# A change to a kernel

A Trainium2 kernel in Tile for eight cores. Each change is traced through the code before it is run; then its result is given, and at the end why.

## The inputs

From the reference program:

~~~python
kernel_name = 'mk_prb_d2_jaxref_r8_4bf721'
~~~

The reference program's inputs, by name, type and shape, before any split over the cores:

~~~text
L0_attn_x: bfloat16 [2, 1024, 512]
L0_attn_Wqkv: bfloat16 [512, 384]
L0_attn_bqkv: bfloat16 [384]
L0_attn_Wo: bfloat16 [128, 512]
L0_attn_bo: bfloat16 [512]
L0_ffn_W_res: bfloat16 [16, 512]
L0_ffn_W_pre: bfloat16 [4, 512]
L0_ffn_W_post: bfloat16 [4, 512]
L0_ffn_H_res_base: bfloat16 [4, 4]
L0_ffn_H_pre_base: bfloat16 [4]
L0_ffn_H_post_base: bfloat16 [4]
L0_ffn_gate: bfloat16 [1]
L0_ffn_W_branch: bfloat16 [128, 128]
L1_attn_Wq: bfloat16 [4096, 512]
L1_attn_Wk_down: bfloat16 [256, 512]
L1_attn_Wv_down: bfloat16 [256, 512]
L1_attn_Wk_up: bfloat16 [1024, 256]
L1_attn_Wv_up: bfloat16 [1024, 256]
L1_attn_Wo: bfloat16 [512, 4096]
L1_ffn_weight: bfloat16 [512, 512]
L1_ffn_lora_A: bfloat16 [8, 512, 16]
L1_ffn_lora_B: bfloat16 [8, 16, 512]
L1_ffn_gw1: bfloat16 [32, 512]
L1_ffn_gb1: bfloat16 [32]
L1_ffn_ln_gamma: bfloat16 [32]
L1_ffn_ln_beta: bfloat16 [32]
L1_ffn_gw2: bfloat16 [8, 32]
L1_ffn_gb2: bfloat16 [8]
~~~

## The kernel

This version passes the check below. Parts that the changes do not touch are left out, as marked.

~~~python
import ml_dtypes
import numpy as np
import concourse.bass as bass
from concourse import mybir
AL = mybir.AluOpType
AF = mybir.ActivationFunctionType
X = mybir.AxisListType.X
F32 = mybir.dt.float32
F16 = mybir.dt.float16
BF = mybir.dt.bfloat16
G8 = [list(range(8))]
ALL = ("core_a", "core_b", "hbm")
OUT_GROUPS = [(0, (7, 6, 5, 4)), (0, (3, 2, 1, 0)), (1, (7, 6, 5, 4)), (1, (3, 2)), (1, (1, 0))]
def input_shard_spec():
    return {
        "L0_attn_x": (None, ALL, None),
        "L1_attn_Wq": (ALL, None),
        "L1_attn_Wk_up": (ALL, None),
        "L1_attn_Wv_up": (ALL, None),
        "L1_attn_Wo": (None, ALL),
    }
def kernel(tc, ins, outs):
    nc = tc.nc
    V, A, G, PE, SP = nc.vector, nc.scalar, nc.gpsimd, nc.tensor, nc.sync
    out = outs[0]
    pid = SP.partition_id()
    eye = np.eye(128, dtype=np.float32)
    c_eye = nc.inline_tensor(eye, name="c_eye")
    c_idh = nc.inline_tensor(eye.astype(np.float16), name="c_idh")
    c_idb = nc.inline_tensor(eye.astype(ml_dtypes.bfloat16), name="c_idb")
    c_mask = nc.inline_tensor(np.triu(np.full((128, 128), -1e30, np.float32), 1).astype(ml_dtypes.bfloat16), name="c_mask")
    c_sel = nc.inline_tensor(np.repeat(np.eye(8, dtype=np.float32)[:, None, :], 128, axis=1), name="c_sel")
    with tc.tile_pool(name="w", bufs=1) as wp, tc.tile_pool(name="wk", bufs=2) as wk, \
            tc.tile_pool(name="ps", bufs=1, space=bass.MemoryType.PSUM) as ps:
        def psS(shape, dt, name):
            return ps.tile(shape, dt, name=name, tag="S", bufs=2)
        def psT(shape, dt, name):
            return ps.tile(shape, dt, name=name, tag="T", bufs=2)
        def psO(shape, dt, name):
            return ps.tile(shape, dt, name=name, tag="O", bufs=1)
        def psR(shape, dt, name):
            return ps.tile(shape, dt, name=name, tag="R", bufs=1)
        xt = wp.tile([128, 2, 512], BF, name="xt")
        idb = wp.tile([128, 128], BF, name="idb")
        idh = wp.tile([128, 128], F16, name="idh")
        w24 = wp.tile([24, 512], BF, name="w24")
        b24 = wp.tile([128, 24], BF, name="b24")
        SP.dma_start(out=xt[:, 0, :], in_=ins["L0_attn_x"][0, :, :])
        A.dma_start(out=idb[:], in_=c_idb[:, :])
        SP.dma_start(out=xt[:, 1, :], in_=ins["L0_attn_x"][1, :, :])
        G.dma_start(out=w24[0:16, :], in_=ins["L0_ffn_W_res"][:, :])
# ... lines 52 to 55 left out
        SP.dma_start(out=b24[:, 20:24], in_=ins["L0_ffn_H_post_base"][:].partition_broadcast(128))
        SP.dma_start(out=idh[:], in_=c_idh[:, :])
        wqkv = wp.tile([128, 4, 384], BF, name="wqkv")
        SP.dma_start(out=wqkv[:], in_=ins["L0_attn_Wqkv"][:, :].rearrange("(c p) n -> p c n", p=128))
        bqkv = wp.tile([128, 3], BF, name="bqkv")
        SP.dma_start(out=bqkv[:], in_=ins["L0_attn_bqkv"][:].rearrange("(t p) -> p t", p=128))
        gate = wp.tile([128, 1], BF, name="gate")
        SP.dma_start(out=gate[:], in_=ins["L0_ffn_gate"][:].partition_broadcast(128))
        wbr = wp.tile([128, 128], BF, name="wbr")
        SP.dma_start(out=wbr[:], in_=ins["L0_ffn_W_branch"][:, :])
        wo0 = wp.tile([128, 512], BF, name="wo0")
        SP.dma_start(out=wo0[:], in_=ins["L0_attn_Wo"][:, :])
        bo0 = wp.tile([1, 512], BF, name="bo0")
        SP.dma_start(out=bo0[:], in_=ins["L0_attn_bo"][:].unsqueeze(0))
        ident = wp.tile([128, 128], F32, name="ident")
        SP.dma_start(out=ident[:], in_=c_eye[:, :])
        nat = wp.tile([128, 16, 512], BF, name="nat", tag="big1")
# ... lines 73 to 76 left out
        wkun = wp.tile([128, 256], BF, name="wkun")
        SP.dma_start(out=wkun[:], in_=ins["L1_attn_Wk_up"][:, :])
        wvun = wp.tile([128, 256], BF, name="wvun")
# ... lines 80 to 82 left out
        loA = wp.tile([128, 4, 8, 16], BF, name="loA")
        for cb in range(4):
            SP.dma_start(out=loA[:, cb, :, :], in_=ins["L1_ffn_lora_A"][:, cb * 128:(cb + 1) * 128, :].rearrange("e p r -> p e r"))
        loB = wp.tile([128, 512], BF, name="loB")
        SP.dma_start(out=loB[:], in_=ins["L1_ffn_lora_B"][:, :, :].rearrange("e r o -> (e r) o"))
        gw1n = wp.tile([32, 512], BF, name="gw1n")
        SP.dma_start(out=gw1n[:], in_=ins["L1_ffn_gw1"][:, :])
        gw2n = wp.tile([8, 32], BF, name="gw2n")
        SP.dma_start(out=gw2n[:], in_=ins["L1_ffn_gw2"][:, :])
        gv = wp.tile([128, 3, 32], BF, name="gv")
        for k, nm in enumerate(("gb1", "ln_gamma", "ln_beta")):
            SP.dma_start(out=gv[:, k, :], in_=ins["L1_ffn_" + nm][:].partition_broadcast(128))
        gb2 = wp.tile([128, 8], BF, name="gb2")
        SP.dma_start(out=gb2[:], in_=ins["L1_ffn_gb2"][:].partition_broadcast(128))
        maskb = wp.tile([128, 128], BF, name="maskb")
        SP.dma_start(out=maskb[:], in_=c_mask[:, :])
        sel = wp.tile([128, 8], F32, name="sel")
        SP.dma_start(out=sel[:], in_=c_sel[bass.ds(pid, 1), :, :].rearrange("o p e -> (o p) e"))
        mhalf = wp.tile([128, 4], F32, name="mhalf")
        G.memset(mhalf[:], -0.5)
        mone = wp.tile([128, 1], F32, name="mone")
        G.memset(mone[:], -1.0)
        oneb = wp.tile([128, 128], BF, name="oneb")
        G.memset(oneb[:], 1.0)
        warm = wp.tile([128, 1], F32, name="warm")
        A.activation(out=warm[:], in_=mone[:], func=AF.Exp)
        Rk = [wp.tile([128, 2, 4, 5], F32, name="Rk%d" % k) for k in range(2)]
        Uk = [wp.tile([128, 2, 4, 5], F32, name="Uk%d" % k) for k in range(2)]
        Sk = [wp.tile([128, 2, 4, 5], F32, name="Sk%d" % k) for k in range(2)]
# ... lines 112 to 114 left out
        w24T = wp.tile([128, 4, 24], BF, name="w24T")
        ptw = psT([128, 4, 24], BF, "ptw")
        for cb in range(4):
            PE.transpose(out=ptw[:, cb, :], in_=w24[:, cb * 128:(cb + 1) * 128], identity=idb[:24, :24])
        A.copy(out=w24T[:], in_=ptw[:])
        xbT = wp.tile([128, 4, 2, 128], BF, name="xbT")
        for b in range(2):
            pt = psS([128, 4, 128], BF, "pt")
            for cb in range(4):
                PE.transpose(out=pt[:, cb, :], in_=xt[:, b, cb * 128:(cb + 1) * 128], identity=idb[:])
            A.copy(out=xbT[:, :, b, :], in_=pt[:])
        lps = psR([128, 3, 24], F32, "lps")
        for cb in range(4):
            PE.matmul(lps[:, 2, :], lhsT=oneb[:], rhs=w24T[:, cb, :], start=(cb == 0), stop=(cb == 3))
        w1s = wp.tile([128, 24], F32, name="w1s")
        A.copy(out=w1s[:], in_=lps[:, 2, :])
# ... lines 131 to 133 left out
        st0 = wp.tile([128, 2, 6], F32, name="st0")
        mv0 = wp.tile([128, 2, 2], F32, name="mv0")
# ... lines 136 to 138 left out
        ve0 = wp.tile([128, 2, 2], F32, name="ve0")
        rq0 = wp.tile([128, 2, 2], F32, name="rq0")
        nm0 = wp.tile([128, 2], F32, name="nm0")
        EPSR = 1.1920929e-07
        V.tensor_scalar(out=ve0[:, 0, :], in0=mv0[:, :, 1], scalar1=1.0 + EPSR, scalar2=EPSR * 1e-5, op0=AL.mult, op1=AL.add)
        V.tensor_scalar(out=ve0[:, 1, :], in0=mv0[:, :, 1], scalar1=1e-5, scalar2=None, op0=AL.add)
        V.tensor_scalar(out=nm0[:], in0=mv0[:, :, 0], scalar1=-1.0, scalar2=None, op0=AL.mult)
        for k in range(2):
            G.tensor_tensor(out=rq0[:, k, :], in0=ve0[:, k, :], in1=mhalf[:, 0:2], op=AL.pow)
        lc = wp.tile([128, 2, 24], F32, name="lc")
        lg = wp.tile([128, 2, 24], F32, name="lg")
# ... lines 150 to 153 left out
        rm = wp.tile([128, 2, 4], F32, name="rm")
        V.tensor_reduce(out=rm[:], in_=lg[:, :, 0:16].rearrange("p b (i j) -> p b i j", i=4), axis=X, op=AL.max)
        Zc = wp.tile([128, 2, 4, 4], F32, name="Zc")
        V.tensor_tensor(out=Zc[:], in0=lg[:, :, 0:16].rearrange("p b (i j) -> p b i j", i=4),
                        in1=rm[:].unsqueeze(3).to_broadcast([128, 2, 4, 4]), op=AL.subtract)
        cm = wp.tile([128, 2, 4], F32, name="cm")
        V.tensor_reduce(out=cm[:], in_=Zc[:].rearrange("p b i j -> p b j i"), axis=X, op=AL.max)
        Zd = wp.tile([128, 2, 4, 4], F32, name="Zd")
        V.tensor_tensor(out=Zd[:], in0=Zc[:], in1=cm[:].unsqueeze(2).to_broadcast([128, 2, 4, 4]), op=AL.subtract)
        Zr = [wp.tile([128, 2, 4, 4], F32, name="Zr%d" % k) for k in range(2)]
        V.tensor_scalar(out=Zr[0][:], in0=Zd[:], scalar1=-6.0, scalar2=None, op0=AL.max)
        ZT = Zr[0][:].rearrange("p b i j -> p b j i")
        V.tensor_tensor(out=Zd[:, :, :, 0:3], in0=Zr[0][:, :, :, 0:3], in1=Zr[0][:, :, :, 1:4], op=AL.subtract)
        V.tensor_tensor(out=Zr[1][:, :, :, 0:3], in0=ZT[:, :, :, 0:3], in1=ZT[:, :, :, 1:4], op=AL.subtract)
        for b in range(2):
            A.activation(out=Uk[0][:, b, :, 0:4], in_=cm[:, b, :].unsqueeze(1).to_broadcast([128, 4, 4]), func=AF.Exp, scale=10.0)
        A.activation(out=Rk[0][:, :, :, 4], in_=Zr[0][:, :, :, 3], func=AF.Exp, scale=10.0)
        A.activation(out=Rk[0][:, :, :, 1:4], in_=Zd[:, :, :, 0:3], func=AF.Exp, scale=10.0)
        A.activation(out=Rk[1][:, :, :, 4], in_=ZT[:, :, :, 3], func=AF.Exp, scale=10.0)
        sk_ready = A.activation(out=Rk[1][:, :, :, 1:4], in_=Zr[1][:, :, :, 0:3], func=AF.Exp, scale=10.0)
        KT = wp.tile([128, 2, 4, 4], F32, name="KT")
        A.activation(out=KT[:], in_=ZT, func=AF.Exp, scale=10.0)
        gsig = wp.tile([128, 1], F32, name="gsig")
        g1 = wp.tile([128, 1], F32, name="g1")
        Pk = wp.tile([128, 2, 4, 4], F32, name="Pk")
        Pg = wp.tile([128, 2, 4, 4], F32, name="Pg")
        def half(k):
            for b in range(2):
                V.tensor_tensor_scan(out=Sk[k][:, b, :, :].rearrange("p r m -> p (r m)"), data0=Rk[k][:, b, :, :].rearrange("p r m -> p (r m)"),
                                     data1=Uk[k][:, b, :, :].rearrange("p r m -> p (r m)"), initial=0.0, op0=AL.mult, op1=AL.add)
            for b in range(2):
                V.reciprocal(out=Uk[1 - k][:, b, :, 0:4], in_=Sk[k][:, b, :, 4].unsqueeze(1).to_broadcast([128, 4, 4]))
# ... lines 186 to 189 left out
        xh = wp.tile([128, 2, 512], F16, name="xh")
        nmr0 = wp.tile([128, 2], F32, name="nmr0")
        G.tensor_tensor(out=nmr0[:], in0=nm0[:], in1=rq0[:, 1, :], op=AL.mult)
        xhT = wp.tile([128, 4, 2, 128], F16, name="xhT")
# ... lines 194 to 200 left out
        ge = wp.tile([128, 1], F32, name="ge")
        gneg = wp.tile([128, 1], F32, name="gneg")
        gab = wp.tile([128, 2], F32, name="gab")
        G.tensor_scalar(out=gab[:, 0:1], in0=gate[:], scalar1=0.0, scalar2=None, op0=AL.min)
        G.tensor_scalar(out=ge[:], in0=gate[:], scalar1=-1.0, scalar2=None, op0=AL.mult)
        G.tensor_scalar(out=gneg[:], in0=ge[:], scalar1=0.0, scalar2=None, op0=AL.min)
        G.tensor_tensor(out=gab[:, 1:2], in0=gab[:, 0:1], in1=gneg[:], op=AL.add)
        gex = wp.tile([128, 3], F32, name="gex")
        A.activation(out=gex[:, 0:2], in_=gab[:], func=AF.Exp)
        G.tensor_scalar(out=gex[:, 1:2], in0=gex[:, 1:2], scalar1=1.0, scalar2=None, op0=AL.add)
        A.activation(out=gex[:, 2:3], in_=gneg[:], func=AF.Exp)
        G.tensor_tensor(out=gex[:, 1:2], in0=gex[:, 1:2], in1=mone[:], op=AL.pow)
        G.tensor_tensor(out=gsig[:], in0=gex[:, 0:1], in1=gex[:, 1:2], op=AL.mult)
        G.tensor_tensor(out=g1[:], in0=gex[:, 2:3], in1=gex[:, 1:2], op=AL.mult)
        hl = lg[:, :, 16:24].rearrange("p b (k n) -> p b k n", k=2)
        hx = wp.tile([128, 2, 2], F32, name="hx")
        V.tensor_reduce(out=hx[:], in_=hl, axis=X, op=AL.max)
        hd = wp.tile([128, 2, 2, 4], F32, name="hd")
        G.tensor_tensor(out=hd[:], in0=hl, in1=hx[:].unsqueeze(3).to_broadcast([128, 2, 2, 4]), op=AL.subtract)
        he = wp.tile([128, 2, 2, 4], F32, name="he")
        A.activation(out=he[:], in_=hd[:], func=AF.Exp)
        hs = wp.tile([128, 2, 2, 2], F32, name="hs")
        G.tensor_tensor(out=hs[:], in0=he[:, :, :, 0:2], in1=he[:, :, :, 2:4], op=AL.add)
        G.tensor_tensor(out=hs[:, :, :, 0], in0=hs[:, :, :, 0], in1=hs[:, :, :, 1], op=AL.add)
        G.tensor_tensor(out=hs[:, :, :, 1], in0=hs[:, :, :, 0], in1=mone[:].unsqueeze(2).to_broadcast([128, 2, 2]), op=AL.pow)
        hp = wp.tile([128, 2, 2, 4], F32, name="hp")
        G.tensor_tensor(out=hp[:], in0=he[:], in1=hs[:, :, :, 1].unsqueeze(3).to_broadcast([128, 2, 2, 4]), op=AL.mult)
        bq = wp.tile([128, 3], F32, name="bq")
        G.tensor_copy(out=bq[:], in_=bqkv[:])
        kv = wp.tile([128, 2, 2, 128], F16, name="kv")
        q0 = wp.tile([128, 2, 128], F16, name="q0")
        for which, dst in ((0, q0[:]), (1, kv[:, 0, :, :])):
            pq = psT([128, 2, 128], F32, "pq")
            for cb in range(4):
                PE.matmul(pq[:], lhsT=wqkv[:, cb, which * 128:(which + 1) * 128], rhs=xhT[:, cb, :, :],
                          start=(cb == 0), stop=(cb == 3))
            A.activation(out=dst, in_=pq[:], func=AF.Identity, bias=bq[:, which:which + 1])
        for b in range(2):
            pq = psT([128, 128], F32, "pq")
            for cb in range(4):
                PE.matmul(pq[:], lhsT=xhT[:, cb, b, :], rhs=wqkv[:, cb, 256:384], start=(cb == 0), stop=(cb == 3))
            A.copy(out=kv[:, 1, b, :], in_=pq[:])
        kvg = wp.tile([128, 8, 2, 2, 128], F16, name="kvg")
        with tc.collective(replica_groups=G8, shared_outs=[kvg[:]], sems=1) as cx:
            inc = cx.remote_dma_broadcast_einops(kvg[:].rearrange("p r a b t -> p r (a b t)"),
                                                 kv[:].rearrange("p a b t -> p (a b t)"),
                                                 remote_sem=cx.sems[0], repeat="R p f -> S p R f")
            cx.wait_inc(cx.sems[0], inc, acquire=[kvg[:]])
        isq = float(1.0 / np.sqrt(128.0))
        x1p = psS([128, 2, 512], F32, "x1p")
        dgp = wp.tile([128, 2, 2, 4, 128], F16, name="dgp")
        dgg = wp.tile([128, 128], F16, name="dgg")
        G.tensor_tensor(out=dgg[:], in0=idh[:], in1=g1[:].to_broadcast([128, 128]), op=AL.mult)
        for b in range(2):
            for k in range(2):
                G.tensor_tensor(out=dgp[:, b, k, :, :], in0=idh[:].unsqueeze(1).to_broadcast([128, 4, 128]),
                                in1=hp[:, b, k, :].unsqueeze(2).to_broadcast([128, 4, 128]), op=AL.mult)
        for b in range(2):
            PE.matmul(x1p[:, b, :], lhsT=idb[:], rhs=xt[:, b, :], start=True, stop=False)
            PE.matmul(x1p[:, b, :], lhsT=oneb[0:1, :], rhs=bo0[:], start=False, stop=False)
            PE.matmul(x1p[:, b, :], lhsT=dgg[:], rhs=xh[:, b, :], start=False, stop=False)
        for b in range(2):
            s0 = psS([128, 1024], F32, "S")
            for hh in range(2):
                PE.matmul(s0[:, hh * 512:(hh + 1) * 512], lhsT=q0[:, b, :], rhs=kvg[:, hh * 4:hh * 4 + 4, 0, b, :],
                          start=True, stop=True)
            nm = wk.tile([128, 1], F32, name="nm0")
            V.tensor_reduce(out=nm[:], in_=s0[:], axis=X, op=AL.max, negate=True)
            nms = wk.tile([128, 1], F32, name="nms0")
            G.tensor_scalar(out=nms[:], in0=nm[:], scalar1=isq, scalar2=None, op0=AL.mult)
            p0 = wk.tile([128, 1024], F16, name="p0")
            l0 = wk.tile([128, 1], F32, name="l0")
            A.activation(out=p0[:], in_=s0[:], func=AF.Exp, scale=isq, bias=nms[:], accum_out=l0[:])
            li = wk.tile([128, 1], F32, name="li0")
            G.tensor_tensor(out=li[:], in0=l0[:], in1=mone[:], op=AL.pow)
            dg = wk.tile([128, 128], F16, name="dg0")
            G.tensor_tensor(out=dg[:], in0=idh[:], in1=li[:].to_broadcast([128, 128]), op=AL.mult)
            o0 = psO([128, 128], F32, "o0")
            for kt in range(8):
# ... lines 280 to 282 left out
                if kt % 4 == 3:
                    ppT = wk.tile([128, 4, 128], F16, name="ppT")
# ... lines 285 to 288 left out
            oT = wk.tile([128, 128], F16, name="oT0")
# ... lines 290 to 294 left out
            xpT = wk.tile([128, 128], F16, name="xpT")
# ... lines 296 to 298 left out
            yb = wk.tile([128, 128], F16, name="yb")
# ... lines 300 to 302 left out
        wqT = wp.tile([128, 4, 4, 128], BF, name="wqT")
        woT = wp.tile([128, 4, 512], BF, name="woT")
        wdT = wp.tile([128, 4, 8, 2, 32], BF, name="wdT")
        wkuT = wp.tile([128, 2, 128], BF, name="wkuT")
        wvuT = wp.tile([128, 2, 128], BF, name="wvuT")
        wfT = wp.tile([128, 4, 512], BF, name="wfT")
        gw1T = wp.tile([128, 4, 32], F32, name="gw1T")
        gw2T = wp.tile([32, 8], F32, name="gw2T")
        def tr4(name):
            return psT([128, 4, 128], BF, "ptw")
        for kv_, src in ((0, wkdn), (1, wvdn)):
# ... lines 314 to 324 left out
        for jj in range(2):
            PE.transpose(out=p4[:, jj, :], in_=wkun[:, jj * 128:(jj + 1) * 128], identity=idb[:])
            PE.transpose(out=p4[:, 2 + jj, :], in_=wvun[:, jj * 128:(jj + 1) * 128], identity=idb[:])
        A.copy(out=wkuT[:], in_=p4[:, 0:2, :])
        A.copy(out=wvuT[:], in_=p4[:, 2:4, :])
        for ob in range(4):
            p4 = tr4("f")
            for cb in range(4):
                PE.transpose(out=p4[:, cb, :], in_=wfn[:, ob, cb * 128:(cb + 1) * 128], identity=idb[:])
            A.copy(out=wfT[:, :, ob * 128:(ob + 1) * 128], in_=p4[:])
        for ob in range(4):
            p4 = tr4("o")
            for h in range(4):
                PE.transpose(out=p4[:, h, :], in_=won[:, ob, h * 128:(h + 1) * 128], identity=idb[:])
            A.copy(out=woT[:, :, ob * 128:(ob + 1) * 128], in_=p4[:])
        p4 = psT([128, 4, 32], BF, "ptw")
        for cb in range(4):
            PE.transpose(out=p4[:, cb, :], in_=gw1n[:, cb * 128:(cb + 1) * 128], identity=idb[:32, :32])
        A.copy(out=gw1T[:], in_=p4[:])
        p4 = psT([32, 8], BF, "ptw")
        PE.transpose(out=p4[:], in_=gw2n[:], identity=idb[:8, :8])
        A.copy(out=gw2T[:], in_=p4[:])
        for b in range(2):
            V.scalar_tensor_tensor(out=Pk[:, b, :, :], in0=KT[:, b, :, :], scalar=gsig[:], in1=Uk[1][:, b, :, 0:4], op0=AL.mult, op1=AL.mult)
        for b in range(2):
            V.tensor_tensor(out=Pg[:, b, :, :], in0=Pk[:, b, :, :], in1=Uk[0][:, b, 0, 0:4].unsqueeze(2).to_broadcast([128, 4, 4]), op=AL.mult)
        x1 = wp.tile([128, 2, 512], F32, name="x1")
        dgr = wp.tile([128, 2, 4, 4, 128], F16, name="dgr", tag="big2")
        st = wp.tile([128, 2, 6], F32, name="ln1_st")
        mv = wp.tile([128, 2, 2], F32, name="ln1_mv")
        rs = wp.tile([128, 2], F32, name="ln1_rs")
        ve = wp.tile([128, 2], F32, name="ln1_ve")
        xn16 = wp.tile([128, 2, 512], F16, name="xn16")
        xn32 = wp.tile([128, 2, 512], F32, name="xn32")
        xnT16 = [wp.tile([128, 4, 128], F16, name="xnT16%d" % b) for b in range(2)]
        xnT32 = wp.tile([128, 2, 4, 128], F32, name="xnT32")
        xg = [wp.tile([128, 8, 4, 128], F16, name="xg%d" % b) for b in range(2)]
        latS = [wp.tile([128, 16, 4, 8], F16, name="latS%d" % b) for b in range(2)]
        LT = [wp.tile([128, 128, 4, 8], F16, name="LT%d" % b) for b in range(2)]
        cnt = wp.tile([128, 16], F32, name="cnt")
        cntg = wp.tile([128, 8, 16], F32, name="cntg")
        with tc.collective(replica_groups=G8, shared_outs=[xg[0][:], xg[1][:], LT[0][:], LT[1][:], cntg[:]], sems=5) as cx:
            def gather(k, dst, src, tile_):
                inc = cx.remote_dma_broadcast_einops(dst, src, remote_sem=cx.sems[k], repeat="R p f -> S p R f")
                cx.wait_inc(cx.sems[k], inc, acquire=[tile_])
            for b in range(2):
                for i in range(4):
                    for j in range(4):
                        k = i * 4 + j
                        if k % 4 == 2:
                            A.activation(out=dgr[:, b, i, j, :], in_=idh[:], func=AF.Copy, scale=Pg[:, b, j, i:i + 1])
                        elif k % 4 == 1:
                            G.tensor_tensor(out=dgr[:, b, i, j, :], in0=idh[:], in1=Pg[:, b, j, i:i + 1].to_broadcast([128, 128]), op=AL.mult)
                        else:
                            V.tensor_scalar(out=dgr[:, b, i, j, :], in0=idh[:], scalar1=Pg[:, b, j, i:i + 1], scalar2=None, op0=AL.mult)
                for i in range(4):
                    for j in range(4):
                        PE.matmul(x1p[:, b, i * 128:(i + 1) * 128], lhsT=dgr[:, b, i, j, :], rhs=xh[:, b, j * 128:(j + 1) * 128],
                                  start=False, stop=(i == 3 and j == 3))
                V.bn_stats(out=st[:, b, :], in_=x1p[:, b, :])
                V.bn_aggr(out=mv[:, b, :], in_=st[:, b, :])
                V.tensor_scalar(out=ve[:, b:b + 1], in0=mv[:, b, 1:2], scalar1=1e-5, scalar2=None, op0=AL.add)
                G.tensor_tensor(out=rs[:, b:b + 1], in0=ve[:, b:b + 1], in1=mhalf[:, 0:1], op=AL.pow)
            for b in range(2):
                V.tensor_scalar(out=xn16[:, b, :], in0=x1p[:, b, :], scalar1=mv[:, b, 0:1], scalar2=rs[:, b:b + 1],
                                op0=AL.subtract, op1=AL.mult)
                pt = psT([128, 4, 128], F16, "pt")
                for cb in range(4):
                    PE.transpose(out=pt[:, cb, :], in_=xn16[:, b, cb * 128:(cb + 1) * 128], identity=idh[:])
                A.copy(out=xnT16[b][:], in_=pt[:])
                gather(b, xg[b][:].rearrange("p r c t -> p r (c t)"), xnT16[b][:].rearrange("p c t -> p (c t)"), xg[b][:])
            for b in range(2):
# ... lines 397 to 416 left out
            oh = wp.tile([128, 2, 2, 8], F32, name="oh")
            tg = wp.tile([128, 2, 2], F32, name="tg")
# ... lines 419 to 422 left out
            hh = wp.tile([128, 2, 32], F32, name="hh")
            V.tensor_tensor(out=hh[:], in0=ph[:], in1=gv[:, 0, :].unsqueeze(1).to_broadcast([128, 2, 32]), op=AL.add)
            hst = wp.tile([128, 2, 6], F32, name="hst")
            hmv = wp.tile([128, 2, 2], F32, name="hmv")
            hrs = wp.tile([128, 2], F32, name="hrs")
# ... lines 428 to 441 left out
            hT = wp.tile([32, 2, 128], F32, name="hT")
# ... lines 443 to 446 left out
            gt = wp.tile([128, 2, 8], F32, name="gt")
            V.tensor_tensor(out=gt[:], in0=pg[:], in1=gb2[:].unsqueeze(1).to_broadcast([128, 2, 8]), op=AL.add)
            m8 = wp.tile([128, 2, 8], F32, name="m8")
            for b in range(2):
                V.max(out=m8[:, b, :], in_=gt[:, b, :])
            for b in range(2):
                V.tensor_tensor(out=oh[:, b, :, :], in0=gt[:, b, :].unsqueeze(1).to_broadcast([128, 2, 8]),
                                in1=m8[:, b, 0:2].unsqueeze(2).to_broadcast([128, 2, 8]), op=AL.is_equal)
            dm = wp.tile([128, 2], F32, name="dm")
            V.tensor_tensor(out=dm[:], in0=m8[:, :, 1], in1=m8[:, :, 0], op=AL.subtract)
            ed = wp.tile([128, 2], F32, name="ed")
            A.activation(out=ed[:], in_=dm[:], func=AF.Exp)
            V.tensor_scalar(out=dm[:], in0=ed[:], scalar1=1.0, scalar2=None, op0=AL.add)
            V.reciprocal(out=tg[:, :, 0], in_=dm[:])
            V.tensor_tensor(out=tg[:, :, 1], in0=tg[:, :, 0], in1=ed[:], op=AL.mult)
            ones = wp.tile([128, 128], F32, name="ones")
            G.memset(ones[:], 1.0)
            pc = psR([128, 16], F32, "ph")
            for b in range(2):
                PE.matmul(pc[:], lhsT=ones[:], rhs=oh[:, b, :, :].rearrange("p k e -> p (k e)"), start=(b == 0), stop=(b == 1))
            V.tensor_copy(out=cnt[:], in_=pc[:])
            gather(4, cntg[:], cnt[:], cntg[:])
        call = wp.tile([128, 16], F32, name="call")
        V.tensor_reduce(out=call[:], in_=cntg[:].rearrange("p r e -> p e r"), axis=X, op=AL.add)
        V.tensor_scalar(out=call[:], in0=call[:], scalar1=768.0, scalar2=0.0625, op0=AL.is_le, op1=AL.mult)
        resid = wp.tile([128, 2, 512], F32, name="resid")
        def ffn(b):
            wk0 = wk.tile([128, 2, 8], F32, name="wk0")
            for k in range(2):
                V.scalar_tensor_tensor(out=wk0[:, k, :], in0=oh[:, b, k, :], scalar=tg[:, b, k:k + 1],
                                       in1=call[:, k * 8:(k + 1) * 8], op0=AL.mult, op1=AL.mult)
            we = wk.tile([128, 8], F32, name="we")
            V.tensor_tensor(out=we[:], in0=wk0[:, 0, :], in1=wk0[:, 1, :], op=AL.add)
            pa = psR([128, 8, 16], F32, "pa")
            for cb in range(4):
                PE.matmul(pa[:], lhsT=xnT16[b][:, cb, :], rhs=loA[:, cb, :, :], start=(cb == 0), stop=(cb == 3))
            tm = wk.tile([128, 8, 16], F16, name="tm")
            V.tensor_tensor(out=tm[:], in0=pa[:], in1=we[:].unsqueeze(2).to_broadcast([128, 8, 16]), op=AL.mult)
            ptm = psT([128, 128], F16, "pt")
            PE.transpose(out=ptm[:], in_=tm[:].rearrange("p e r -> p (e r)"), identity=idh[:])
            tmT = wk.tile([128, 128], F16, name="tmT")
            A.copy(out=tmT[:], in_=ptm[:])
            pf = psR([128, 512], F32, "pa")
            for cb in range(4):
                PE.matmul(pf[:], lhsT=xnT16[b][:, cb, :], rhs=wfT[:, cb, :], start=(cb == 0), stop=False)
            PE.matmul(pf[:], lhsT=tmT[:], rhs=loB[:], start=False, stop=True)
            V.tensor_tensor(out=resid[:, b, :], in0=pf[:], in1=x1[:, b, :], op=AL.add)
        QT = wp.tile([128, 4, 2, 1024], F16, name="QT", tag="big1")
        KVt = wp.tile([128, 2, 2, 1024], F16, name="KVt", tag="big2")
        KTt = KVt[:, 0, :, :]
        Vt = KVt[:, 1, :, :].rearrange("p b (h d) -> p b h d", h=8)
        def project_q(b, hf, h):
            pq = psT([128, 512], F32, "pp")
            for cb in range(4):
                PE.matmul(pq[:], lhsT=wqT[:, cb, h, :], rhs=xg[b][:, hf * 4:hf * 4 + 4, cb, :], start=(cb == 0), stop=(cb == 3))
            A.activation(out=QT[:, h, b, hf * 512:(hf + 1) * 512], in_=pq[:], func=AF.Copy, scale=isq)
        def project_k(b, hf):
            pk = psT([128, 512], F32, "pp")
            for jj in range(2):
                PE.matmul(pk[:], lhsT=wkuT[:, jj, :], rhs=LT[b][:, :, jj, hf * 4:hf * 4 + 4].rearrange("p a h -> p h a"),
                          start=(jj == 0), stop=(jj == 1))
            V.tensor_copy(out=KTt[:, b, hf * 512:(hf + 1) * 512], in_=pk[:])
        def project_v(b, hf):
            pv = psT([128, 4, 128], F32, "pp")
            for h4 in range(4):
                for jj in range(2):
                    PE.matmul(pv[:, h4, :], lhsT=LT[b][:, :, 2 + jj, hf * 4 + h4], rhs=wvuT[:, jj, :], start=(jj == 0), stop=(jj == 1))
            V.tensor_copy(out=Vt[:, b, hf * 4:hf * 4 + 4, :], in_=pv[:])
        def units(b):
            return [lambda hf=hf, h=h: project_q(b, hf, h) for hf in (1, 0) for h in range(4)] + \
                   [lambda hf=hf: project_k(b, hf) for hf in range(2)] + [lambda hf=hf: project_v(b, hf) for hf in range(2)]
        TILES = [(g, gi, b, t) for g, (b, tiles) in enumerate(OUT_GROUPS) for gi, t in enumerate(tiles)]
        state = {"ev": 0}
        parts = [wp.tile([128, len(tiles), 512], BF, name="part%d" % g) for g, (b, tiles) in enumerate(OUT_GROUPS)]
        Ps, dgs = {}, {}
        def scores(k):
            g, gi, b, t = TILES[k]
            n = (t + 1) * 128
            P = Ps[k] = wk.tile([128, 4, n], F16, name="P", tag="P")
            nmx = wk.tile([128, 4], F32, name="nmx")
            ls = wk.tile([128, 4], F32, name="ls")
            inv = wk.tile([128, 4], F32, name="inv")
            dg = dgs[k] = wk.tile([128, 4, 128], F16, name="dg")
            hstep = 1 if n > 512 else 2
            for h0 in range(0, 4, hstep):
                s = psS([128, 1024], F32, "S")
                for hx_ in range(hstep):
                    h = h0 + hx_
                    o = hx_ * 512
                    lq = QT[:, h, b, t * 128:(t + 1) * 128]
                    for c0 in range(0, n, 512):
                        c1 = min(n, c0 + 512)
                        last = c1 == n
                        PE.matmul(s[:, o + c0:o + c1], lhsT=lq, rhs=KTt[:, b, c0:c1], start=True, stop=not last)
                        if last:
                            PE.matmul(s[:, o + n - 128:o + n], lhsT=idb[:], rhs=maskb[:], start=False, stop=True)
                if hstep == 1:
                    V.tensor_reduce(out=nmx[:, h0:h0 + 1], in_=s[:, 0:n], axis=X, op=AL.max, negate=True)
                else:
                    V.tensor_reduce(out=nmx[:, h0:h0 + 2], in_=s[:].rearrange("p (a k) -> p a k", a=2)[:, :, 0:n],
                                    axis=X, op=AL.max, negate=True)
                for hx_ in range(hstep):
                    h = h0 + hx_
                    A.activation(out=P[:, h, :], in_=s[:, hx_ * 512:hx_ * 512 + n], func=AF.Exp, bias=nmx[:, h:h + 1],
                                 accum_out=ls[:, h:h + 1])
                V.reciprocal(out=inv[:, h0:h0 + hstep], in_=ls[:, h0:h0 + hstep])
                G.tensor_tensor(out=dg[:, h0:h0 + hstep, :], in0=idh[:].unsqueeze(1).to_broadcast([128, hstep, 128]),
                                in1=inv[:, h0:h0 + hstep].unsqueeze(2).to_broadcast([128, hstep, 128]), op=AL.mult)
        def values(k):
            g, gi, b, t = TILES[k]
            P, dg = Ps.pop(k), dgs.pop(k)
            po = psO([128, 512], F32, "po")
            for kt in range(t + 1):
                pp = psT([128, 512], F32, "pp")
                for h in range(4):
                    PE.matmul(pp[:, h * 128:(h + 1) * 128], lhsT=P[:, h, kt * 128:(kt + 1) * 128], rhs=dg[:, h, :], start=True, stop=True)
                PT = wk.tile([128, 512], F16, name="PT", bufs=4)
                state["ev"] += 1
                if state["ev"] % 2 == 0:
                    A.copy(out=PT[:], in_=pp[:])
                else:
                    V.tensor_copy(out=PT[:], in_=pp[:])
                PE.matmul(po[:], lhsT=Vt[:, b, kt, :], rhs=PT[:], start=(kt == 0), stop=(kt == t))
            OT = wk.tile([128, 4, 128], F16, name="OT")
            A.copy(out=OT[:].rearrange("p h q -> p (h q)"), in_=po[:])
            pr = psR([128, 512], F32, "pa")
            for h in range(4):
                PE.matmul(pr[:], lhsT=OT[:, h, :], rhs=woT[:, h, :], start=(h == 0), stop=(h == 3))
            V.scalar_tensor_tensor(out=parts[g][:, gi, :], in0=resid[:, b, :], scalar=sel[:, t:t + 1], in1=pr[:],
                                   op0=AL.mult, op1=AL.add)
        def emit(g):
            b, tiles = OUT_GROUPS[g]
            ng = len(tiles)
            part = parts[g]
            ro = wk.tile([16, ng * 512], BF, name="ro", tag="ro", bufs=1)
            fin = wk.tile([128, ng, 512], BF, name="fin", tag="fin", bufs=1)
            with tc.collective(replica_groups=G8, shared_ins=[part[:]], shared_outs=[ro[:], fin[:]], sems=2) as cx:
                inc = cx.remote_dma_broadcast_einops(ro[:], part[:].rearrange("p g n -> p (g n)"), remote_sem=cx.sems[0],
                                                     reduce="R (S h) n -> S h n", op=AL.add)
                cx.wait_inc(cx.sems[0], inc, acquire=[ro[:]])
                inc = cx.remote_dma_broadcast_einops(fin[:].rearrange("p g n -> p (g n)"), ro[:], remote_sem=cx.sems[1],
                                                     repeat="R h n -> S (R h) n")
                cx.wait_inc(cx.sems[1], inc, acquire=[fin[:]])
            for gi, t in enumerate(tiles):
                SP.dma_start(out=out[b, t * 128:(t + 1) * 128, :], in_=fin[:, gi, :])
        for u in units(0):
            u()
        fill = units(1)
        scores(0)
        ffn(0)
        for k in range(16):
            if k < 15:
                if k == 7:
                    while fill:
                        fill.pop(0)()
                scores(k + 1)
            for _ in range(2):
                if fill:
                    fill.pop(0)()
            if k == 4:
                ffn(1)
            values(k)
            if k == 15 or TILES[k + 1][0] != TILES[k][0]:
                emit(TILES[k][0])
~~~

## The check

Each version is built for the chip and then run in the instruction-level simulator with its race detector on. The run must end, and the outputs must be finite and agree with the reference within bounds. A version can fail by a data race, a semaphore race, a deadlock, NaN or inf, wrong values, a read of memory that it has not written, or a refusal by the build. The simulator fills memory that was never written with NaN and refuses most reads of bytes that still belong to an earlier tile. Tile gives a tile its slot at its first write; tiles of one tag take their slots in the order in which the code first writes them, while other ready work may be reordered; a deadlock over slots is found when the kernel is built.

## Change 1, to the kernel above

~~~diff
--- before.py
+++ after.py
@@ -28,7 +28,9 @@
     c_eye = nc.inline_tensor(eye, name="c_eye")
     c_idh = nc.inline_tensor(eye.astype(np.float16), name="c_idh")
     c_idb = nc.inline_tensor(eye.astype(ml_dtypes.bfloat16), name="c_idb")
-    c_mask = nc.inline_tensor(np.triu(np.full((128, 128), -1e30, np.float32), 1).astype(ml_dtypes.bfloat16), name="c_mask")
+    mask = np.zeros((128, 1024), np.float32)
+    mask[:, 896:] = np.triu(np.full((128, 128), -1e30, np.float32), 1)
+    c_mask = nc.inline_tensor(mask.astype(ml_dtypes.bfloat16), name="c_mask")
     c_sel = nc.inline_tensor(np.repeat(np.eye(8, dtype=np.float32)[:, None, :], 128, axis=1), name="c_sel")
     with tc.tile_pool(name="w", bufs=1) as wp, tc.tile_pool(name="wk", bufs=2) as wk, \
             tc.tile_pool(name="ps", bufs=1, space=bass.MemoryType.PSUM) as ps:
@@ -94,7 +96,7 @@
             SP.dma_start(out=gv[:, k, :], in_=ins["L1_ffn_" + nm][:].partition_broadcast(128))
         gb2 = wp.tile([128, 8], BF, name="gb2")
         SP.dma_start(out=gb2[:], in_=ins["L1_ffn_gb2"][:].partition_broadcast(128))
-        maskb = wp.tile([128, 128], BF, name="maskb")
+        maskb = wp.tile([128, 1024], BF, name="maskb")
         SP.dma_start(out=maskb[:], in_=c_mask[:, :])
         sel = wp.tile([128, 8], F32, name="sel")
         SP.dma_start(out=sel[:], in_=c_sel[bass.ds(pid, 1), :, :].rearrange("o p e -> (o p) e"))
@@ -240,7 +242,7 @@
             for cb in range(4):
                 PE.matmul(pq[:], lhsT=xhT[:, cb, b, :], rhs=wqkv[:, cb, 256:384], start=(cb == 0), stop=(cb == 3))
             A.copy(out=kv[:, 1, b, :], in_=pq[:])
-        kvg = wp.tile([128, 8, 2, 2, 128], F16, name="kvg")
+        kvg = wp.tile([128, 8, 2, 2, 128], F16, name="kvg", tag="big3")
         with tc.collective(replica_groups=G8, shared_outs=[kvg[:]], sems=1) as cx:
             inc = cx.remote_dma_broadcast_einops(kvg[:].rearrange("p r a b t -> p r (a b t)"),
                                                  kv[:].rearrange("p a b t -> p (a b t)"),
@@ -360,7 +362,7 @@
         xnT32 = wp.tile([128, 2, 4, 128], F32, name="xnT32")
         xg = [wp.tile([128, 8, 4, 128], F16, name="xg%d" % b) for b in range(2)]
         latS = [wp.tile([128, 16, 4, 8], F16, name="latS%d" % b) for b in range(2)]
-        LT = [wp.tile([128, 128, 4, 8], F16, name="LT%d" % b) for b in range(2)]
+        LT = [wp.tile([128, 128, 4, 8], F16, name="LT%d" % b, tag="big%d" % (3 + b)) for b in range(2)]
         cnt = wp.tile([128, 16], F32, name="cnt")
         cntg = wp.tile([128, 8, 16], F32, name="cntg")
         with tc.collective(replica_groups=G8, shared_outs=[xg[0][:], xg[1][:], LT[0][:], LT[1][:], cntg[:]], sems=5) as cx:
@@ -482,7 +484,7 @@
                 PE.matmul(pa[:], lhsT=xnT16[b][:, cb, :], rhs=loA[:, cb, :, :], start=(cb == 0), stop=(cb == 3))
             tm = wk.tile([128, 8, 16], F16, name="tm")
             V.tensor_tensor(out=tm[:], in0=pa[:], in1=we[:].unsqueeze(2).to_broadcast([128, 8, 16]), op=AL.mult)
-            ptm = psT([128, 128], F16, "pt")
+            ptm = psR([128, 128], F16, "pa")
             PE.transpose(out=ptm[:], in_=tm[:].rearrange("p e r -> p (e r)"), identity=idh[:])
             tmT = wk.tile([128, 128], F16, name="tmT")
             A.copy(out=tmT[:], in_=ptm[:])
@@ -516,95 +518,140 @@
             return [lambda hf=hf, h=h: project_q(b, hf, h) for hf in (1, 0) for h in range(4)] + \
                    [lambda hf=hf: project_k(b, hf) for hf in range(2)] + [lambda hf=hf: project_v(b, hf) for hf in range(2)]
         TILES = [(g, gi, b, t) for g, (b, tiles) in enumerate(OUT_GROUPS) for gi, t in enumerate(tiles)]
+        NT = len(TILES)
         state = {"ev": 0}
-        parts = [wp.tile([128, len(tiles), 512], BF, name="part%d" % g) for g, (b, tiles) in enumerate(OUT_GROUPS)]
-        Ps, dgs = {}, {}
-        def scores(k):
+        parts = {}
+        Ps, invs = {}, {}
+        def score_units(k):
             g, gi, b, t = TILES[k]
             n = (t + 1) * 128
             P = Ps[k] = wk.tile([128, 4, n], F16, name="P", tag="P")
             nmx = wk.tile([128, 4], F32, name="nmx")
             ls = wk.tile([128, 4], F32, name="ls")
-            inv = wk.tile([128, 4], F32, name="inv")
-            dg = dgs[k] = wk.tile([128, 4, 128], F16, name="dg")
+            inv = invs[k] = wk.tile([128, 4], F16, name="inv")
             hstep = 1 if n > 512 else 2
-            for h0 in range(0, 4, hstep):
+            def unit(h0):
                 s = psS([128, 1024], F32, "S")
                 for hx_ in range(hstep):
                     h = h0 + hx_
                     o = hx_ * 512
-                    lq = QT[:, h, b, t * 128:(t + 1) * 128]
                     for c0 in range(0, n, 512):
                         c1 = min(n, c0 + 512)
-                        last = c1 == n
-                        PE.matmul(s[:, o + c0:o + c1], lhsT=lq, rhs=KTt[:, b, c0:c1], start=True, stop=not last)
-                        if last:
-                            PE.matmul(s[:, o + n - 128:o + n], lhsT=idb[:], rhs=maskb[:], start=False, stop=True)
-                if hstep == 1:
-                    V.tensor_reduce(out=nmx[:, h0:h0 + 1], in_=s[:, 0:n], axis=X, op=AL.max, negate=True)
-                else:
-                    V.tensor_reduce(out=nmx[:, h0:h0 + 2], in_=s[:].rearrange("p (a k) -> p a k", a=2)[:, :, 0:n],
-                                    axis=X, op=AL.max, negate=True)
+                        PE.matmul(s[:, o + c0:o + c1], lhsT=QT[:, h, b, t * 128:(t + 1) * 128], rhs=KTt[:, b, c0:c1], start=True, stop=True)
                 for hx_ in range(hstep):
                     h = h0 + hx_
-                    A.activation(out=P[:, h, :], in_=s[:, hx_ * 512:hx_ * 512 + n], func=AF.Exp, bias=nmx[:, h:h + 1],
-                                 accum_out=ls[:, h:h + 1])
-                V.reciprocal(out=inv[:, h0:h0 + hstep], in_=ls[:, h0:h0 + hstep])
-                G.tensor_tensor(out=dg[:, h0:h0 + hstep, :], in0=idh[:].unsqueeze(1).to_broadcast([128, hstep, 128]),
-                                in1=inv[:, h0:h0 + hstep].unsqueeze(2).to_broadcast([128, hstep, 128]), op=AL.mult)
-        def values(k):
+                    o = hx_ * 512
+                    sm = wk.tile([128, 1024], F32, name="sm", bufs=3)
+                    V.tensor_tensor_reduce(out=sm[:, 0:n], in0=s[:, o:o + n], in1=maskb[:, 1024 - n:1024], scale=-1.0, scalar=3.0e38,
+                                           op0=AL.add, op1=AL.min, accum_out=nmx[:, h:h + 1])
+                    A.activation(out=P[:, h, :], in_=sm[:, 0:n], func=AF.Exp, bias=nmx[:, h:h + 1], scale=-1.0, accum_out=ls[:, h:h + 1])
+                if h0 + hstep == 4:
+                    with nc.allow_low_precision("softmax weights"):
+                        V.reciprocal(out=inv[:], in_=ls[:])
+            return [lambda h0=h0: unit(h0) for h0 in range(0, 4, hstep)]
+        def value_units(k):
             g, gi, b, t = TILES[k]
-            P, dg = Ps.pop(k), dgs.pop(k)
-            po = psO([128, 512], F32, "po")
-            for kt in range(t + 1):
-                pp = psT([128, 512], F32, "pp")
+            P, inv = Ps.pop(k), invs.pop(k)
+            po = {}
+            PTs = {}
+            chunks = [list(range(c, min(c + 2, t + 1))) for c in range(0, t + 1, 2)]
+            def trans(c):
+                kts = chunks[c]
+                pp = psT([128, 2, 512], F16, "pp")
+                for j, kt in enumerate(kts):
+                    for h in range(4):
+                        PE.transpose(out=pp[:, j, h * 128:(h + 1) * 128], in_=P[:, h, kt * 128:(kt + 1) * 128], identity=idh[:])
+                PT = PTs[c] = wk.tile([128, 2, 512], F16, name="PT", bufs=3)
+                state["ev"] += 1
+                m = len(kts)
+                if state["ev"] % 3 == 0:
+                    A.copy(out=PT[:, 0:m, :], in_=pp[:, 0:m, :])
+                else:
+                    V.tensor_copy(out=PT[:, 0:m, :], in_=pp[:, 0:m, :])
+            def av(c):
+                if c == 0:
+                    po[0] = psO([128, 512], F32, "po")
+                for j, kt in enumerate(chunks[c]):
+                    PE.matmul(po[0][:], lhsT=Vt[:, b, kt, :], rhs=PTs[c][:, j, :], start=(kt == 0), stop=(kt == t))
+            invB = {}
+            def inverse():
+                pb = psR([128, 512], F32, "pa")
                 for h in range(4):
-                    PE.matmul(pp[:, h * 128:(h + 1) * 128], lhsT=P[:, h, kt * 128:(kt + 1) * 128], rhs=dg[:, h, :], start=True, stop=True)
-                PT = wk.tile([128, 512], F16, name="PT", bufs=4)
-                state["ev"] += 1
-                if state["ev"] % 2 == 0:
-                    A.copy(out=PT[:], in_=pp[:])
-                else:
-                    V.tensor_copy(out=PT[:], in_=pp[:])
-                PE.matmul(po[:], lhsT=Vt[:, b, kt, :], rhs=PT[:], start=(kt == 0), stop=(kt == t))
-            OT = wk.tile([128, 4, 128], F16, name="OT")
-            A.copy(out=OT[:].rearrange("p h q -> p (h q)"), in_=po[:])
-            pr = psR([128, 512], F32, "pa")
-            for h in range(4):
-                PE.matmul(pr[:], lhsT=OT[:, h, :], rhs=woT[:, h, :], start=(h == 0), stop=(h == 3))
-            V.scalar_tensor_tensor(out=parts[g][:, gi, :], in0=resid[:, b, :], scalar=sel[:, t:t + 1], in1=pr[:],
-                                   op0=AL.mult, op1=AL.add)
+                    PE.matmul(pb[:, h * 128:(h + 1) * 128], lhsT=inv[:, h:h + 1].to_broadcast([128, 128]), rhs=idh[:], start=True, stop=True)
+                invB[0] = wk.tile([128, 512], F32, name="invB")
+                A.copy(out=invB[0][:], in_=pb[:])
+            OT = {}
+            def norm():
+                OT[0] = wk.tile([128, 4, 128], F16, name="OT")
+                V.tensor_tensor(out=OT[0][:].rearrange("p h q -> p (h q)"), in0=po[0][:], in1=invB[0][:], op=AL.mult)
+            def oproj():
+                if gi == 0:
+                    parts[g] = wk.tile([128, 4, 512], BF, name="part")
+                pr = psR([128, 512], F32, "pa")
+                for h in range(4):
+                    PE.matmul(pr[:], lhsT=OT[0][:, h, :], rhs=woT[:, h, :], start=(h == 0), stop=(h == 3))
+                V.scalar_tensor_tensor(out=parts[g][:, gi, :], in0=resid[:, b, :], scalar=sel[:, t:t + 1], in1=pr[:],
+                                       op0=AL.mult, op1=AL.add)
+                if gi == len(OUT_GROUPS[g][1]) - 1:
+                    emit(g)
+            nchunk = len(chunks)
+            us = []
+            for c in range(nchunk + 1):
+                if c < nchunk:
+                    us.append(lambda c=c: trans(c))
+                if c == min(1, nchunk - 1):
+                    us.append(inverse)
+                if c >= 1:
+                    us.append(lambda c=c: av(c - 1))
+            us.append(norm)
+            return us, oproj
         def emit(g):
             b, tiles = OUT_GROUPS[g]
             ng = len(tiles)
             part = parts[g]
-            ro = wk.tile([16, ng * 512], BF, name="ro", tag="ro", bufs=1)
-            fin = wk.tile([128, ng, 512], BF, name="fin", tag="fin", bufs=1)
+            ro = wk.tile([16, 4 * 512], BF, name="ro")
+            fin = wk.tile([128, 4, 512], BF, name="fin")
             with tc.collective(replica_groups=G8, shared_ins=[part[:]], shared_outs=[ro[:], fin[:]], sems=2) as cx:
-                inc = cx.remote_dma_broadcast_einops(ro[:], part[:].rearrange("p g n -> p (g n)"), remote_sem=cx.sems[0],
+                inc = cx.remote_dma_broadcast_einops(ro[:, 0:ng * 512], part[:, 0:ng, :].rearrange("p g n -> p (g n)"), remote_sem=cx.sems[0],
                                                      reduce="R (S h) n -> S h n", op=AL.add)
                 cx.wait_inc(cx.sems[0], inc, acquire=[ro[:]])
-                inc = cx.remote_dma_broadcast_einops(fin[:].rearrange("p g n -> p (g n)"), ro[:], remote_sem=cx.sems[1],
+                inc = cx.remote_dma_broadcast_einops(fin[:, 0:ng, :].rearrange("p g n -> p (g n)"), ro[:, 0:ng * 512], remote_sem=cx.sems[1],
                                                      repeat="R h n -> S (R h) n")
                 cx.wait_inc(cx.sems[1], inc, acquire=[fin[:]])
             for gi, t in enumerate(tiles):
                 SP.dma_start(out=out[b, t * 128:(t + 1) * 128, :], in_=fin[:, gi, :])
+        def merge(a, b):
+            res = []
+            na, nb = len(a), len(b)
+            j = 0
+            for i, u in enumerate(a):
+                res.append(u)
+                while j < nb and (j + 1) * na <= (i + 1) * nb:
+                    res.append(b[j])
+                    j += 1
+            return res + b[j:]
         for u in units(0):
             u()
         fill = units(1)
-        scores(0)
-        ffn(0)
-        for k in range(16):
-            if k < 15:
+        for u in score_units(0):
+            u()
+        late = None
+        for k in range(NT):
+            us, oproj = value_units(k)
+            seq = us[:2] + ([late] if late is not None else []) + us[2:]
+            if k < NT - 1:
                 if k == 7:
-                    while fill:
-                        fill.pop(0)()
-                scores(k + 1)
-            for _ in range(2):
-                if fill:
-                    fill.pop(0)()
+                    for u in fill:
+                        u()
+                    fill = []
+                su = score_units(k + 1)
+                fl = [fill.pop(0) for _ in range(min(2, len(fill)))]
+                seq = merge(seq, merge(su, fl))
+            for u in seq:
+                u()
+            if k == 0:
+                ffn(0)
             if k == 4:
                 ffn(1)
-            values(k)
-            if k == 15 or TILES[k + 1][0] != TILES[k][0]:
-                emit(TILES[k][0])
+            late = oproj
+        late()
~~~

### Trace

1. Hunks in order.
- `c_mask` grows to [128,1024], with the triangle in columns 896 to 1023.
- `maskb` grows to match: 256 to 2048 bytes.
- `kvg` gets tag `big3`; `LT[0]` gets `big3` and `LT[1]` `big4` (pool `wp`, one slot each).
- `ptm` in `ffn` moves from PSUM tag T to tag R.
- The score loop drops the mask matmul and uses `V.tensor_tensor_reduce` into `sm` (3 slots). `dg` goes; `inv` becomes F16.
- `values` becomes units: PE transposes, `av`, `inverse`, `norm`, a delayed `oproj`.
- `parts` moves to `wk` with 2 slots; `ro` and `fin` get 2 slots and fixed size.
- The driver merges units, delays `oproj` by one tile, and moves `ffn(0)` after tile 0.

2. Mask. For t=7, n=1024, the slice is `maskb[:, 0:1024]`; for t=3, n=512, it is 512:1024; for t=0, n=128, it is 896:1024. Each ends with the triangle and has zeros before it, which is the diagonal block. The one DMA fills all 1024 columns. This agrees.

3. Score arithmetic. `sm` is (s + mask) times -1.0 and `nmx` is the min of it from 3.0e38, that is, minus the row maximum, if scale applies after op0 and scalar seeds the reduction. `A.activation(... bias=nmx, scale=-1.0)` then gives exp(s + mask - max). A masked entry has `sm` = 1e30, so the exponent's argument is -1e30 and the result 0. All finite. Operands: `s` is the only PSUM input, `maskb` is in SBUF, and everything starts at partition 0. The Trainium skill allows VectorE one PSUM tensor input. It does not give this instruction's scale and scalar semantics, so some risk remains there.

4. Score PSUM. For n=1024 two matmuls fill the two banks with `start=True, stop=True`. For n≤512 head 0 uses columns 0:n and head 1 uses 512:512+n, so reads `s[:, o:o+n]` touch only written columns. No accumulation remains there.

5. `inv`. Does the reciprocal read all four `ls` columns after they are written? With hstep 1 it runs at h0=3, with hstep 2 at h0=2; both are the last unit. Row sums lie between about 1 and 1024, so the inverse is at least about 0.00098, normal in F16. The write sits inside `nc.allow_low_precision`.

6. Transposes. `pp` is [128,2,512] F16 = 2048 bytes, one bank. Input F16, output F16, identity F16; the skill says transposes write the input dtype. Each 128-element run is even and aligned to 4 bytes, so every element lands at its address. Their flag clears affect bits, not data, and nothing accumulates in that bank. For t=6 the last chunk has one block: the copy takes `pp[:, 0:1, :]` and `av` reads j=0 only, so no unwritten half is read.

7. `inverse`. lhsT is `inv[:, h:h+1]` broadcast with step 0 to 128 columns, rhs is `idh`. Output [d, q] = sum over k of inv[k] I[k,q] = inv[q,h], at column h*128+q. `po` has partition d and column h*128+q, because PT columns are ordered (h, q). `norm` multiplies matching elements. Is the zero-step stationary legal? The skill's PE page states a column-step range for fast weight load of -1023 to 1024, which includes 0. The four matmuls use disjoint columns, each complete in itself, so later flag clears lose nothing.

8. Unit order, first tile t=7: four chunks. Units are trans0, trans1, inverse, av0, trans2, av1, trans3, av2, av3, norm. PT has three slots: PT3 needs PT0's slot, and av0 stands earlier. Last tile t=0: one chunk; units trans0, inverse, av0, norm. `us[:2]` is trans0, inverse, then `late`, then av0. `pr` in tag R follows `pb`, whose sole reader, the A.copy to `invB`, needs nothing later. `po` of tile k-1 is read by its `norm` before av0 of tile k. No slot cycle.

9. P, `inv`, `ls`. P(k+1) is first written during tile k, with P(k) live and P(k-1) fully transposed in iteration k-1: two slots suffice. `value_units(k)` pops `Ps[k]` before `score_units(k+1)` creates the next. `merge` emits all of b: at its last trip the bound is (j+1)*na ≤ na*nb, true through j = nb-1.

10. Fill and ffn. `units(1)` has 12 units, two per tile, finished at k=5; batch 1 scores start at k=7 (tile 8). `resid` for b=0 is written by `ffn(0)` at the end of k=0; its first reader is `oproj` 0 in k=1. `ffn(1)` ends k=4; its reader is the `oproj` of tile 8, in k=9. Within ffn on tag R, `pa` is read by `tm` before `ptm` is written, `ptm` is read by `tmT` before `pf`. A chain, no cycle. PSUM stays 4+2+1+1 = 8 banks.

11. `big3`. LT[0] is filled from peers; could a peer write while `kvg` is still read? `LT[0][:]` is declared in `shared_outs`, so the collective's handshake covers this tile, whose slot follows the release of `kvg`. `kvg`'s printed reader is the `s0` matmul, before the second collective, and nothing there needs that collective; lines 280 to 282 are left out but lie before too. `kvg` is 8*2*2*128*2 = 8192 bytes, `LT` 128*4*8*2 = 8192.

12. `emit`. With ng=2 the tile `part` holds 2 unwritten rows, but the DMA reads `part[:, 0:ng, :]`, the next reads `ro[:, 0:ng*512]`, and the output reads `fin[:, gi, :]` for gi<2. `emit` follows the last `oproj` of its group; the final `late()` covers tile 15. Group g+2's `part` waits for group g's collective, which was issued earlier. Order is the same on all cores.

13. Space. Change in bytes: maskb +1792, big3 -8192, parts -16384+8192, dg -2048, sm +12288, PT +2048, invB +4096, ro +4096, fin +4096: about +9984 net. Printed `wp` tiles: preload, constants and weights through `bqkv`…`oneb` 32800; routing, `xbT`, `xh`, `xhT`, `kv`, `q0` to 43776; big3 51968; dgp, dgg 56320; transposed weights 74272; x1 and big2 86560; LN tiles 99008; xg, latS, big4 125632; the gate tiles, ones, call, resid about 132640. `wk`: layer-0 and ffn tiles 9664, P 16384, small 192, sm 12288, PT 6144, invB 4096, OT 2048, part, ro, fin 24576: 75392. Sum about 208032 against about 208 KiB. The margin is under 5 KiB. `nat` has 16 blocks, the number that Wq, Wo, the 512-wide FFN weight and two down weights would fill, but lines 73 to 82 do not show it, so no overflow is established.

14. Weighing. Dependencies, shapes and slots all close. The riskiest new access is the peers' write of `LT[0]` over `kvg`; `shared_outs=[xg[0][:], xg[1][:], LT[0][:], ...]` closes it. Remaining doubts are SBUF space and the accepted form of `tensor_tensor_reduce`, both build refusals. The forecast is a pass.

Verdict before the run: it passes the check (chance of passing: 77 in 100).

### Result

The version failed with a data race.

~~~text
concourse.bass_interp.WorkerRaceCondition: Worker process crashed during simulation: 7 (exit code 1)
Worker 7 raised bass_rust.RaceCondition: Multi-core race on part_2261: prior op issued by core 6, current op issued by core 6 (detected on core 6)
WRITE(part_2261) without proper synchronization with prior op READ(part_1578) that updates collective_6_88 to 8, but this WRITE only waited on collective_6_88 >= 0.
Prior Instruction I-1877 :  PL RemoteDMABroadcastHostgenTriggerAnt wait:S[monotonic_255]>=R[Pool_monotonic_255_cnt] out=[dt.bfloat16@ro_1873_set:[[2048, 16], [1, 2048]]] in=[dt.bfloat16@part_1578_set:[[2048, 128], [1, 2048]]] contiguous_bytes=4096 remote_sem=107 remote_sem_name=collective_6_88 local_sem_update=SyncUpdate(sync_type='semaphore', id=130, ant_name='DMAHOSTGEN1_88', update_mode='sem-add-imm', update_value=16, update_reg=None) src_stride_d=4194304 src_stride_i=262144 src_stride_j=0 dst_stride_s=0 dst_stride_i=262144 dst_stride_j=0 dim_i=16 dim_j=1 dst_shared=False cce=1 cce_dtype=6  [cut]
Current Instruction I-2267 : DVE TensorScalarPtr wait:S[PE_88]>=875 out=[dt.bfloat16@part_2261_set:[[2048, 128], [1, 512]]] in=[dt.float32@resid_1312_set+512:[[1024, 128], [1, 512]], dt.float32@sel_163_set+7:[[8, 128], [1, 1]], dt.float32@pa_2262_set:[[512, 128], [1, 512]]] op0=AluOpType.mult reverse0=False op1=AluOpType.add reverse1=False apply_transpose=False is_tensor_scalar_addr=False is_scalar_tensor_tensor=True is_tensor_tensor_scan=False negate_second_output=False  update:S[DVE_88]++1 layer=timed_kernel
Prior Instruction Traceback:
File "kernel.py", line 651, in kernel
u()
File "kernel.py", line 596, in oproj
emit(g)
File "kernel.py", line 615, in emit
inc = cx.remote_dma_broadcast_einops(ro[:, 0:ng * 512], part[:, 0:ng, :].rearrange("p g n -> p (g n)"), remote_sem=cx.sems[0],
~~~

## Trying a fix

The message names core 6: I-1877, the reducing pull of `emit(0)`, reads `part_1578`; I-2267 writes `part_2261` and waited for `collective_6_88 >= 0`, although that read takes it to 8. Its text is cut after `cce_dtype=6`. `resid+512` and `sel+7` give b=1, t=7: tile 8, first of group 2. `parts[g] = wk.tile(...)` set this off: with two slots, group 2 takes group 0's. A reducing broadcast is a read by all eight cores, and `remote_sem` counts their reads of this source up to 64. `wait_inc` names only `ro[:]`, so it holds no rewrite of `part`. The repair must order later writes behind that count. Separate tiles would cost 8192 bytes, more than the margin that step 13 leaves. The other broadcasts are pushes, whose sources no peer reads.

~~~diff
--- before.py
+++ after.py
@@ -615,5 +615,5 @@
                 inc = cx.remote_dma_broadcast_einops(ro[:, 0:ng * 512], part[:, 0:ng, :].rearrange("p g n -> p (g n)"), remote_sem=cx.sems[0],
                                                      reduce="R (S h) n -> S h n", op=AL.add)
-                cx.wait_inc(cx.sems[0], inc, acquire=[ro[:]])
+                cx.wait_inc(cx.sems[0], inc, acquire=[ro[:]], acquire_for_writing=[part[:]])
                 inc = cx.remote_dma_broadcast_einops(fin[:, 0:ng, :].rearrange("p g n -> p (g n)"), ro[:, 0:ng * 512], remote_sem=cx.sems[1],
                                                      repeat="R h n -> S (R h) n")
~~~

The count becomes a use of `part`, so the slot of group 0 is released to group 2 only after all 64 increments; groups 3 and 4 follow the same rule. No cycle arises, because the reads of group g need nothing from group g+2. Space is unchanged. The risks are a tracker that does not carry the wait over to the next tile in the slot, and a later fault in the half-filled groups with ng=2 or in the reuse of `ro` and `fin`. Chance of passing: 82 in 100.

The patched version passed the check.

The run confirms that ordering later writes of `part` behind the announced count cures the fault; the patched version was not run on a chip. The wait adds no other order and keeps the two-slot tile. The first write of group g+2 now waits for the peers' reads of group g. `emit` is the one printed place with a `reduce=` broadcast, so no second line needs it.

## Why change 1 failed

The deciding rule comes from the tools' source: a `wait_inc` executes nothing by default; this core's later accesses of the buffers that its `acquire=` names wait for the count, and naming only the destination does not by itself make a later write of the source wait. Before the change each group had its own `part%d` tile, never rewritten after its `emit`, so no such wait was needed.

On a chip nothing printed shows a pull being overtaken, with the rewrite five tiles after the `emit`.

The trace in hindsight. Step 12 went wrong: "Group g+2's `part` waits for group g's collective, which was issued earlier." It took for granted that slot reuse waits for the remote reads. Reading the two `acquire=` lists of `emit` beside the new two-slot `part`, and counting the first three of the five groups against two slots, shows group 2's first `oproj` in iteration k=9 writing the source that group 0 emitted in k=4. Groups 3 and 4 reuse the slots of groups 1 and 2 in the same way; in the patched version the same line covers them.

Step 14's sentence "Dependencies, shapes and slots all close" was false for the same slot. It ranked the `LT[0]` reuse as riskiest and looked only at the destination side of a collective; the sharing of `big3` remains in the patched version, which passed. Recounted, step 13's net of 9984 bytes and its 75392 for `wk` hold, as do the unit orders of step 8. Step 13's space doubt did not come true: the failing version was built and reached simulation, and the patch adds no tile.

To carry over. When the bytes of a tile that is the source of a `reduce=` broadcast are written again, in the same tile or in a later tile of its slot, check that the write is ordered after the peers' reads. An `acquire=` or `acquire_for_writing=` that names the source gives this order; naming only the destination does not by itself.
